# DLRM forward pass: embedding lookup, pairwise interaction and three-layer top network

A Trainium2 kernel in raw Bass, and a series of changes to it. Each change is traced through the code, then its result is given.

The batch is processed in `NT` tiles of 128 samples. The gather queue fetches most embedding rows with indirect DMAs into `rows`, while the smallest tables are loaded whole and their rows are selected on the tensor engine by matmuls with the one-hot matrices in `hot`. For each tile the tensor engine transposes the gathered rows, multiplies each sample's 27 vectors among themselves (`interact`) and runs three dense layers; the layers trail the interaction, so tile t overlaps with tiles t - 1 and t - 2. The vector and scalar engines split the copies out of PSUM into `vT`, `z_sb`, `h1_sb`, `h2_sb` and `y_sb`, and the sync engine loads tables and weights and stores the output. All order between engines comes from explicit semaphores that count finished steps (tiles, picks, groups) or DMA completions, while each engine runs its own instructions in program order.

## The inputs

The reference program's inputs, by name, type and shape:

~~~text
r_dense_x: float32 [512, 128]
ids: int32 [512, 26]
tbl_0: float32 [1250, 128]
tbl_1: float32 [125000, 128]
tbl_2: float32 [1000, 128]
tbl_3: float32 [1000, 128]
tbl_4: float32 [1250, 128]
tbl_5: float32 [1000, 128]
tbl_6: float32 [1250, 128]
tbl_7: float32 [12500, 128]
tbl_8: float32 [1000, 128]
tbl_9: float32 [1250, 128]
tbl_10: float32 [1250, 128]
tbl_11: float32 [12500, 128]
tbl_12: float32 [12500, 128]
tbl_13: float32 [1000, 128]
tbl_14: float32 [1000, 128]
tbl_15: float32 [12500, 128]
tbl_16: float32 [1250, 128]
tbl_17: float32 [1000, 128]
tbl_18: float32 [1250, 128]
tbl_19: float32 [1000, 128]
tbl_20: float32 [12500, 128]
tbl_21: float32 [1250, 128]
tbl_22: float32 [1250, 128]
tbl_23: float32 [1250, 128]
tbl_24: float32 [12500, 128]
tbl_25: float32 [1250, 128]
W_top1: float32 [479, 512]
b_top1: float32 [512]
W_top2: float32 [512, 256]
b_top2: float32 [256]
W_top3: float32 [256, 1]
~~~

## The kernel

This version passes the check below.

~~~python
import concourse.bass as bass
from concourse import mybir
from contextlib import ExitStack
ALU = mybir.AluOpType
ACT = mybir.ActivationFunctionType
F32 = mybir.dt.float32
F32R = mybir.dt.float32r
I32 = mybir.dt.int32
U32 = mybir.dt.uint32
P = 128
BANK = 512
NF = 26
NV = NF + 1
HALF = NV // 2
SLOT = 32
SLOTS = P // SLOT
GT = 4
SHARED = SLOTS - 1
ALONE = NV - 2 * SHARED * GT
TG = 4
QB = 16
WARM = 23
EARLY = 8
LATE = 2
def feature_order(n_rows):
    by_size = sorted(range(NF), key=lambda f: n_rows[f])
    early, late = by_size[:EARLY], by_size[EARLY:EARLY + LATE]
    gathered = [f for f in range(NF) if f not in early + late]
    return gathered, late, early
def lower_column(r, g):
    return 1 + SHARED * g + r if r < SHARED else HALF * g
def has_upper(r, c, a):
    return r < SHARED and (a < c or a > c + HALF)
def dlrm_tower(nc, xT, ids, ids_rows, tables, upper, w1, w1x, b1, w2, b2, w3, out):
    B = ids.shape[0]
    D = xT.shape[0]
    N1, N2 = w2.shape
    C1, C2 = N1 // P, N2 // P
    NT = B // P
    QN = P // SLOTS
    QH = QN // QB
    gathered_f, late_f, early_f = feature_order([a.shape[0] for a in tables])
    GF = gathered_f + late_f
    PF = early_f + late_f
    NPF = len(PF)
    NG = len(gathered_f)
    entry = [LATE + i for i in range(EARLY)] + list(range(LATE))
    DENSE = NPF
    def groups(n):
        return [range(a, min(a + TG, n)) for a in range(0, n, TG)]
    GROUPS_0, GROUPS = groups(NG + LATE), groups(NG)
    LAST = len(GROUPS) - 1
    AFTER_PICK = {EARLY - 1 - len(GROUPS_0) + k: k for k in range(len(GROUPS_0))}
    L1_AFTER = {1: (0,), 2:(1,2), LAST: (3,), }
    assert C1 == 4 and C2 == 2
    W_AFTER = EARLY - 1
    AHEAD = 4
    KP = 125
    PLACES = [tables[f].shape[0] // KP for f in PF]
    R_MAX = max(PLACES)
    assert all(KP * r == tables[f].shape[0] for r, f in zip(PLACES, PF))
    assert len(set(PLACES[:EARLY])) == 1 and len(set(PLACES[EARLY:])) <= 1
    HOTS = [sum(r - 1 for r in PLACES[:i]) for i in range(NPF)]
    assert D == P and QB * NV <= BANK and B <= BANK
    ctx = ExitStack()
    with ctx:
        def sb(name, shape, dt=F32):
            return ctx.enter_context(nc.sbuf_tensor(name, shape, dt))
        def pb(name, shape):
            return ctx.enter_context(nc.psum_tensor(name, shape, F32))
        def sem(name):
            return ctx.enter_context(nc.semaphore(name))
        ident = sb("ident", [P, P])
        row_id = [sb(f"row_id{s}", [KP, R_MAX], I32) for s in range(2)]
        minus_row = [sb(f"minus_row{s}", [KP, 1]) for s in range(2)]
        apart = sb("apart", [KP, 2, B])
        idx = sb("idx", [P, NT, NF], I32)
        picks = sb("picks", [KP, NPF, B], I32)
        tbl = sb("tbl", [KP, AHEAD, R_MAX, D])
        tbl_hi = sb("tbl_hi", [KP, 2, R_MAX, D], F32R)
        tbl_lo = sb("tbl_lo", [KP, 2, R_MAX, D], F32R)
        hot = [sb(f"hot{i}", [KP, R_MAX, B], F32R) for i in range(2)]
        px = sb("px", [D, NPF + 1, B])
        w1_sb = sb("w1_sb", [P, GT, N1])
        w1x_sb = sb("w1x_sb", [D, N1])
        w2_sb = sb("w2_sb", [P, C1, N2])
        w3_sb = sb("w3_sb", [P, C2])
        b1_sb = sb("b1_sb", [P, C1])
        b2_sb = sb("b2_sb", [P, C2])
        rows = sb("rows", [P, NG + LATE, D])
        upper_sb = sb("upper_sb", [P, GT], I32)
        vT = sb("vT", [D, P, NV])
        z_sb = sb("z_sb", [P, GT, P])
        h1_sb = sb("h1_sb", [P, C1, P])
        h2_sb = sb("h2_sb", [P, C2, P])
        y_sb = sb("y_sb", [P, NT])
        tr_ps = [pb(f"tr_ps{i}", [P, TG, P]) for i in range(2)]
        z_ps = pb("z_ps", [P, QH, BANK])
        h1_ps = [pb(f"h1_ps{s}", [P, BANK]) for s in range(2)]
        h2_ps = [pb(f"h2_ps{m}", [P, BANK]) for m in range(C2)]
        y_ps = h2_ps[0][:, P:P + 1]
        ids_loaded = sem("ids_loaded")
        picks_loaded = [sem(f"picks_loaded{i}") for i in range(NPF)]
        tbl_loaded = [sem(f"tbl_loaded{i}") for i in range(NPF)]
        w_loaded = sem("w_loaded")
        x_loaded = sem("x_loaded")
        ident_zero = sem("ident_zero")
        ident_made = sem("ident_made")
        row_id_made = sem("row_id_made")
        z_cleared = sem("z_cleared")
        hi_made = sem("hi_made")
        lo_made = sem("lo_made")
        minus_row_made = sem("minus_row_made")
        hot_made = sem("hot_made")
        apart_made = sem("apart_made")
        last_hot_made = sem("last_hot_made")
        picked = sem("picked")
        pick_kept = sem("pick_kept")
        gathered = [sem(f"gathered{k}") for k in range(len(GROUPS_0))]
        transposed = [sem(f"transposed{k}") for k in range(len(GROUPS_0))]
        vt_copied = [sem(f"vt_copied{k}") for k in range(len(GROUPS_0))]
        px_placed = sem("px_placed")
        z_made = [sem(f"z_made{h}") for h in range(QH)]
        lower_moved = [[sem(f"lower_moved{h}_{j}") for j in range(SLOTS)] for h in range(QH)]
        z_moved = sem("z_moved")
        h1_made = [sem(f"h1_made{c}") for c in range(C1)]
        h1_kept = [sem(f"h1_kept{c}") for c in range(C1)]
        h2_made = [sem(f"h2_made{m}") for m in range(C2)]
        h2_kept = [sem(f"h2_kept{m}") for m in range(C2)]
        y_made = sem("y_made")
        y_kept = sem("y_kept")
        stored = sem("stored")
        N_W = 7
        block = ctx.enter_context(nc.Block())
        def pick_cols(i):
            return slice(0 if i < EARLY else P, B)
        @block.sync
        def _(sp):
            sp.dma_start(idx[:, :, :], ids.rearrange("(p t) f -> p t f", t=NT)).then_inc(ids_loaded, 16)
            for i, f in enumerate(PF):
                sp.dma_start(picks[:, i, :], ids_rows[i:i + 1, :].broadcast_to([KP, B])).then_inc(picks_loaded[i], 16)
                if i >= AHEAD:
                    sp.wait_ge(hi_made, i - AHEAD + 1)
                    sp.wait_ge(lo_made, i - AHEAD + 1)
                sp.dma_start(tbl[:, i % AHEAD, 0:PLACES[i], :], tables[f].rearrange("(p r) d -> p r d", p=KP))\
                    .then_inc(tbl_loaded[i], 16)
            sp.dma_start(px[:, DENSE, :], xT).then_inc(x_loaded, 16)
            sp.wait_ge(hi_made, W_AFTER)
            for dst, src in ((upper_sb, upper), (b1_sb, b1), (b2_sb, b2), (w3_sb, w3), (w1x_sb, w1x), (w1_sb, w1),
                             (w2_sb, w2.rearrange("(c p) n -> p c n", p=P))):
                sp.dma_start(dst[:], src).then_inc(w_loaded, 16)
            sp.wait_ge(y_kept, NT)
            sp.dma_start(out.rearrange("(p t) o -> p (t o)", t=NT), y_sb[:, :]).then_inc(stored, 16)
            sp.wait_ge(stored, 16)
        @block.gpsimd
        def _(pool):
            for s in range(2):
                pool.iota(row_id[s][:, :], [[1, R_MAX]], base=0, channel_multiplier=PLACES[-s]).then_inc(row_id_made, 1)
            pool.wait_ge(ident_zero, 1)
            pool.affine_select(out=ident[:, :], in_=ident[:, :], compare_op=ALU.not_equal, fill=1.0,
                               base=0, pattern=[[-1, P]], channel_multiplier=1).then_inc(ident_made, 1)
            pool.wait_ge(ids_loaded, 16)
            for t in range(NT):
                for k, group in enumerate(GROUPS if t else GROUPS_0):
                    if t:
                        pool.wait_ge(transposed[k], t)
                    for u in group:
                        pool.indirect_dma_start(
                            rows[:, u, :], None, tables[GF[u]],
                            bass.IndirectOffsetOnAxis(idx[:, t, GF[u]:GF[u] + 1].bitcast(U32), 0),
                        ).then_inc(gathered[k], 16)
        @block.tensor
        def _(pe):
            def pick(i):
                R, cols = PLACES[i], pick_cols(i)
                acc = h1_ps[i % 2][:, cols]
                if i >= 2:
                    pe.wait_ge(pick_kept, i - 1)
                pe.wait_ge(hi_made, i + 1)
                for r in range(R):
                    if r < R - 1:
                        pe.wait_ge(hot_made, HOTS[i] + r + 1)
                    else:
                        pe.wait_ge(last_hot_made, i + 1)
                    nc.tensor.matmul(acc, tbl_hi[:, i % 2, r, :], hot[i % 2][:, r, cols], start=(r == 0), stop=False)
                pe.wait_ge(lo_made, i + 1)
                for r in range(R):
                    last = nc.tensor.matmul(acc, tbl_lo[:, i % 2, r, :], hot[i % 2][:, r, cols],
                                            start=False, stop=(r == R - 1))
                last.then_inc(picked, 1)
            def transpose(t, k, of_tile, before):
                pe.wait_ge(gathered[k], 16 * (len(GROUPS_0[k]) + t * len(GROUPS[k])) if before else 16 * len(of_tile[k]))
                if k >= 2:
                    pe.wait_ge(vt_copied[k - 2], t + 1)
                elif before:
                    pe.wait_ge(vt_copied[max(j for j in range(len(before)) if j % 2 == k)], t)
                for i, u in enumerate(of_tile[k]):
                    last = nc.tensor.transpose(tr_ps[k % 2][:, i, :], rows[:, u, :], ident[:, :])
                last.then_inc(transposed[k], 1)
            def interact(t, of_tile):
                for k in range(len(of_tile)):
                    pe.wait_ge(vt_copied[k], t + 1)
                pe.wait_ge(px_placed, t + 1)
                for q in range(QN):
                    for j in range(SLOTS):
                        v = vT[:, QN * j + q, :]
                        c = NV * (q % QB)
                        last = nc.tensor.matmul(z_ps[SLOT * j:SLOT * j + NV, q // QB, c:c + NV], v, v,
                                                start=True, stop=True)
                    if q % QB == QB - 1:
                        last.then_inc(z_made[q // QB], 1)
            def layer1(t, chunks):
                for c in chunks:
                    n = slice(P * c, P * c + P)
                    acc = h1_ps[c % 2][:, P * (c // 2):P * (c // 2) + P]
                    if c >= 2:
                        pe.wait_ge(h1_kept[c - 2], t + 1)
                    nc.tensor.matmul(acc, w1x_sb[:, n], px[:, DENSE, bass.ds(P * t, P)], start=True, stop=False)
                    if c == 0:
                        pe.wait_ge(z_moved, t + 1)
                    for g in range(GT):
                        last = nc.tensor.matmul(acc, w1_sb[:, g, n], z_sb[:, g, :], start=False, stop=(g == GT - 1))
                    last.then_inc(h1_made[c], 1)
            def layer2(t):
                for m in range(C2):
                    for c in range(C1):
                        if m == 0:
                            pe.wait_ge(h1_kept[c], t + 1)
                        last = nc.tensor.matmul(h2_ps[m][:, 0:P], w2_sb[:, c, P * m:P * m + P],
                                                h1_sb[:, c, :], start=(c == 0), stop=(c == C1 - 1))
                    last.then_inc(h2_made[m], 1)
            def layer3(t):
                for m in range(C2):
                    pe.wait_ge(h2_kept[m], t + 1)
                    last = nc.tensor.matmul(y_ps, h2_sb[:, m, :], w3_sb[:, m:m + 1],
                                            start=(m == 0), stop=(m == C2 - 1))
                last.then_inc(y_made, 1)
            pe.wait_ge(ident_made, 1)
            for i in range(WARM):
                nc.tensor.transpose(tr_ps[0][:, i % TG, :], ident[:, :], ident[:, :])
            for i in range(EARLY):
                pick(i)
                if i in AFTER_PICK:
                    transpose(0, AFTER_PICK[i], GROUPS_0, None)
            for k in range(2):
                transpose(1, k, GROUPS, GROUPS_0)
            interact(0, GROUPS_0)
            for i in range(EARLY, NPF):
                pick(i)
            def step(t, first):
                for k in range(len(GROUPS)):
                    if not (first and k < 2):
                        transpose(t, k, GROUPS, GROUPS)
                    if k == 1 and first:
                        pe.wait_ge(w_loaded, 16 * N_W)
                        pe.wait_ge(pick_kept, NPF)
                    elif k == 1:
                        layer3(t - 2)
                    if k in L1_AFTER:
                        layer1(t - 1, L1_AFTER[k])
                interact(t, GROUPS)
                layer2(t - 1)
            step(1, True)
            with pe.Fori(2, NT) as t:
                step(t, False)
            layer1(NT - 1, (0,))
            layer3(NT - 2)
            layer1(NT - 1, (1, 2, 3))
            layer2(NT - 1)
            layer3(NT - 1)
        def copy_group(eng, copy, t, k, of_tile):
            eng.wait_ge(transposed[k], t + 1)
            g = of_tile[k]
            copy(vT[:, :, g[0]:g[-1] + 1].rearrange("d p f -> d f p"), tr_ps[k % 2][:, 0:len(g), :])\
                .then_inc(vt_copied[k], 1)
        def z_part(h, j, r, upper):
            n = GT if r < SHARED else ALONE
            c = lower_column(r, 0) + upper * HALF
            stride = lower_column(r, 1) - lower_column(r, 0)
            src = z_ps[SLOT * j:SLOT * j + NV, h, 0:QB * NV]\
                .rearrange("f (q g) -> f g q", g=NV)[:, c:c + stride * (n - 1) + 1:stride]
            at = QN * j + QB * h
            dst = z_sb[SLOT * r:SLOT * r + NV, 0:n, at:at + QB]
            return dst, src
        @block.vector
        def _(dve):
            copy = nc.vector.tensor_copy
            def keep_h1(t, c):
                dve.wait_ge(h1_made[c], t + 1)
                nc.vector.tensor_scalar(h1_sb[:, c, :], h1_ps[0][:, P * (c // 2):P * (c // 2) + P], b1_sb[:, c:c + 1],
                                        0.0, ALU.add, ALU.max).then_inc(h1_kept[c], 1)
            def place_upper(t):
                for h in range(QH):
                    for j in range(SLOTS):
                        dve.wait_ge(w_loaded, 16 * N_W)
                        dve.wait_ge(lower_moved[h][j], t + 1)
                        for r in range(SHARED):
                            dst, src = z_part(h, j, r, True)
                            mask = upper_sb[SLOT * r:SLOT * r + NV, :].unsqueeze(2).broadcast_to([NV, GT, QB])
                            last = nc.vector.copy_predicated(dst, mask, src)
                last.then_inc(z_moved, 1)
            nc.vector.memset(ident[:, :], 0.0).then_inc(ident_zero, 1)
            nc.vector.memset(z_sb[:, :, :], 0.0).then_inc(z_cleared, 1)
            dve.wait_ge(row_id_made, 2)
            for s in range(2):
                R = PLACES[-s]
                nc.vector.tensor_scalar(minus_row[s][:, :], row_id[s][:, R - 1:R], -1.0, None, ALU.mult)\
                    .then_inc(minus_row_made, 1)
            for i in range(NPF):
                R, cols = PLACES[i], pick_cols(i)
                dve.wait_ge(picks_loaded[i], 16)
                if i >= 2:
                    dve.wait_ge(picked, i - 1)
                for r in range(R - 1):
                    nc.vector.tensor_scalar(hot[i % 2][:, r, cols], picks[:, i, cols], row_id[i >= EARLY][:, r:r + 1], None,
                                            ALU.is_equal).then_inc(hot_made, 1)
                dve.wait_ge(hi_made, i + 1)
                nc.vector.tensor_tensor(tbl_lo[:, i % 2, 0:R, :], tbl[:, i % AHEAD, 0:R, :], tbl_hi[:, i % 2, 0:R, :].bitcast(F32),
                                        ALU.subtract).then_inc(lo_made, 1)
            dve.wait_ge(z_made[QH - 1], 1)
            copy_group(dve, copy, 1, 0, GROUPS)
            place_upper(0)
            def step(t, first):
                if not first:
                    copy_group(dve, copy, t, 0, GROUPS)
                keep_h1(t - 1, 0)
                copy_group(dve, copy, t, 2, GROUPS)
                keep_h1(t - 1, 2)
                for k in range(4, len(GROUPS), 2):
                    copy_group(dve, copy, t, k, GROUPS)
                place_upper(t)
            step(1, True)
            with dve.Fori(2, NT) as t:
                step(t, False)
            for c in (0, 2):
                keep_h1(NT - 1, c)
        @block.scalar
        def _(act):
            def copy(dst, src):
                return nc.scalar.activation(dst, src, ACT.Copy)
            def place_px(t):
                copy(vT[:, :, NG:NV].rearrange("d p f -> d f p"), px[:, :, bass.ds(P * t, P)]).then_inc(px_placed, 1)
            def move_lower(t):
                for h in range(QH):
                    act.wait_ge(z_made[h], t + 1)
                    for j in range(SLOTS):
                        for r in range(SLOTS):
                            dst, src = z_part(h, j, r, False)
                            last = copy(dst, src)
                        last.then_inc(lower_moved[h][j], 1)
            def keep_h1(t, c):
                act.wait_ge(h1_made[c], t + 1)
                nc.scalar.activation(h1_sb[:, c, :], h1_ps[1][:, P * (c // 2):P * (c // 2) + P], ACT.Relu,
                                     bias=b1_sb[:, c:c + 1]).then_inc(h1_kept[c], 1)
            def keep_h2(t):
                for m in range(C2):
                    act.wait_ge(h2_made[m], t + 1)
                    nc.scalar.activation(h2_sb[:, m, :], h2_ps[m][:, 0:P], ACT.Relu,
                                         bias=b2_sb[:, m:m + 1]).then_inc(h2_kept[m], 1)
            def keep_y(t):
                act.wait_ge(y_made, t + 1)
                copy(y_sb[:, bass.ds(t, 1)], y_ps).then_inc(y_kept, 1)
            def keep_pick(i):
                act.wait_ge(picked, i + 1)
                if i < EARLY:
                    first = copy(vT[:, :, NG + entry[i]], h1_ps[i % 2][:, 0:P])
                    if i == EARLY - 1:
                        first.then_inc(px_placed, 1)
                copy(px[:, entry[i], pick_cols(i)], h1_ps[i % 2][:, pick_cols(i)]).then_inc(pick_kept, 1)
                if i in AFTER_PICK:
                    copy_group(act, copy, 0, AFTER_PICK[i], GROUPS_0)
            def prepare_pick(i):
                R, cols, s = PLACES[i], pick_cols(i), int(i >= EARLY)
                act.wait_ge(tbl_loaded[i], 16)
                if i >= 2:
                    act.wait_ge(picked, i - 1)
                copy(tbl_hi[:, i % 2, 0:R, :], tbl[:, i % AHEAD, 0:R, :]).then_inc(hi_made, 1)
                act.wait_ge(picks_loaded[i], 16)
                act.wait_ge(minus_row_made, s + 1)
                nc.scalar.activation(apart[:, i % 2, cols], picks[:, i, cols], ACT.Abs, bias=minus_row[s][:, :])\
                    .then_inc(apart_made, 1)
                act.wait_ge(apart_made, i + 1)
                nc.scalar.activation(hot[i % 2][:, R - 1, cols], apart[:, i % 2, cols], ACT.Relu, bias=1.0, scale=-1.0)\
                    .then_inc(last_hot_made, 1)
            for i in range(EARLY):
                prepare_pick(i)
                if i >= 2:
                    keep_pick(i - 2)
            act.wait_ge(x_loaded, 16)
            copy(vT[:, :, NF], px[:, DENSE, 0:P])
            for i in range(EARLY, NPF):
                keep_pick(i - 2)
                prepare_pick(i)
            for i in range(NPF - 2, EARLY):
                keep_pick(i)
            act.wait_ge(z_cleared, 1)
            move_lower(0)
            for i in range(max(NPF - 2, EARLY), NPF):
                keep_pick(i)
            act.wait_ge(pick_kept, NPF)
            act.wait_ge(w_loaded, 16 * N_W)
            def step(t, layer3_due):
                copy_group(act, copy, t, 1, GROUPS)
                if layer3_due:
                    keep_y(t - 2)
                place_px(t)
                keep_h1(t - 1, 1)
                copy_group(act, copy, t, 3, GROUPS)
                keep_h1(t - 1, 3)
                move_lower(t)
                keep_h2(t - 1)
            step(1, False)
            with act.Fori(2, NT) as t:
                step(t, True)
            keep_y(NT - 2)
            for c in (1, 3):
                keep_h1(NT - 1, c)
            keep_h2(NT - 1)
            keep_y(NT - 1)
def kernel(**inputs):
    import numpy as np
    import concourse.bacc as bacc
    from concourse.bass_utils import run_bass_kernel_spmd
    nc = bacc.Bacc("TRN2", target_bir_lowering=False, num_devices=1)
    arrays = {}
    def dram(name, a):
        arrays[name] = np.ascontiguousarray(a)
        return nc.dram_tensor(name, a.shape, mybir.dt.from_np(a.dtype), kind="ExternalInput").ap()
    x = np.asarray(inputs["r_dense_x"])
    ids = np.asarray(inputs["ids"])
    tables = [np.asarray(inputs[f"tbl_{i}"]) for i in range(NF)]
    W1 = np.asarray(inputs["W_top1"])
    NT = x.shape[0] // P
    gathered, late, early = feature_order([a.shape[0] for a in tables])
    order = gathered + late + early + [NF]
    pair = {fg: n for n, fg in enumerate(zip(*(i.tolist() for i in np.triu_indices(NV, k=1))))}
    w1 = np.zeros((P, GT, W1.shape[1]), W1.dtype)
    upper = np.zeros((P, GT), np.int32)
    left = dict(pair)
    for g in range(GT):
        for r in range(SLOTS if g < ALONE else SHARED):
            for a in range(NV):
                c = lower_column(r, g)
                at = SLOT * r + a, g
                upper[at] = has_upper(r, c, a)
                c += HALF * upper[at]
                n = left.pop((min(order[a], order[c]), max(order[a], order[c])), None)
                if n is not None:
                    w1[at] = W1[n]
    assert not left
    def by_tile(a):
        return a.reshape(a.shape[0], P, NT).transpose(0, 2, 1).reshape(a.shape)
    args = [dram("xT", by_tile(x.T)), dram("ids", ids), dram("ids_rows", by_tile(ids.T[early + late])),
            [dram(f"tbl_{i}", a) for i, a in enumerate(tables)],
            dram("upper", upper), dram("w1", w1), dram("w1x", W1[len(pair):]),
            dram("b1", np.asarray(inputs["b_top1"]).reshape(-1, P).T),
            dram("w2", np.asarray(inputs["W_top2"])),
            dram("b2", np.asarray(inputs["b_top2"]).reshape(-1, P).T),
            dram("w3", np.asarray(inputs["W_top3"]).reshape(-1, P).T)]
    out = nc.dram_tensor("y", (x.shape[0], 1), F32, kind="ExternalOutput").ap()
    dlrm_tower(nc, *args, out)
    return run_bass_kernel_spmd(nc, [arrays], core_ids=[0]).results[0]["y"]
~~~

## The check

Each version is built for the chip and then run in the instruction-level simulator with its race detector on. The run must end, and the outputs must be finite and agree with the reference within bounds. A version can fail by a data race (a PSUM bank conflict among them), a semaphore race, a deadlock, NaN or inf, wrong values, a read of memory that it has not written, or a refusal by the build. The simulator fills memory that was never written with NaN and refuses most reads of bytes that still belong to an earlier tile.

## Change 1, to the kernel above

~~~diff
--- before.py
+++ after.py
@@ -87,7 +87,7 @@
         w3_sb = sb("w3_sb", [P, C2])
         b1_sb = sb("b1_sb", [P, C1])
         b2_sb = sb("b2_sb", [P, C2])
-        rows = sb("rows", [P, NG + LATE, D])
+        rows = [sb(f"rows{s}", [P, NG + LATE, D]) for s in range(2)]
         upper_sb = sb("upper_sb", [P, GT], I32)
         vT = sb("vT", [D, P, NV])
         z_sb = sb("z_sb", [P, GT, P])
@@ -116,7 +116,7 @@
         last_hot_made = sem("last_hot_made")
         picked = sem("picked")
         pick_kept = sem("pick_kept")
-        gathered = [sem(f"gathered{k}") for k in range(len(GROUPS_0))]
+        gathered = [[sem(f"gathered{s}_{k}") for k in range(len(GROUPS_0))] for s in range(2)]
         transposed = [sem(f"transposed{k}") for k in range(len(GROUPS_0))]
         vt_copied = [sem(f"vt_copied{k}") for k in range(len(GROUPS_0))]
         px_placed = sem("px_placed")
@@ -162,13 +162,13 @@
             pool.wait_ge(ids_loaded, 16)
             for t in range(NT):
                 for k, group in enumerate(GROUPS if t else GROUPS_0):
-                    if t:
-                        pool.wait_ge(transposed[k], t)
+                    if t >= 2:
+                        pool.wait_ge(transposed[k], 1 if t == 2 else t)
                     for u in group:
                         pool.indirect_dma_start(
-                            rows[:, u, :], None, tables[GF[u]],
+                            rows[t == 1][:, u, :], None, tables[GF[u]],
                             bass.IndirectOffsetOnAxis(idx[:, t, GF[u]:GF[u] + 1].bitcast(U32), 0),
-                        ).then_inc(gathered[k], 16)
+                        ).then_inc(gathered[t == 1][k], 16)
         @block.tensor
         def _(pe):
             def pick(i):
@@ -189,13 +189,15 @@
                                             start=False, stop=(r == R - 1))
                 last.then_inc(picked, 1)
             def transpose(t, k, of_tile, before):
-                pe.wait_ge(gathered[k], 16 * (len(GROUPS_0[k]) + t * len(GROUPS[k])) if before else 16 * len(of_tile[k]))
+                s = int(before is GROUPS_0)
+                looped = before is GROUPS
+                pe.wait_ge(gathered[s][k], 16 * ((t - 1) * len(GROUPS[k]) + len(GROUPS_0[k])) if looped else 16 * len(of_tile[k]))
                 if k >= 2:
                     pe.wait_ge(vt_copied[k - 2], t + 1)
                 elif before:
                     pe.wait_ge(vt_copied[max(j for j in range(len(before)) if j % 2 == k)], t)
                 for i, u in enumerate(of_tile[k]):
-                    last = nc.tensor.transpose(tr_ps[k % 2][:, i, :], rows[:, u, :], ident[:, :])
+                    last = nc.tensor.transpose(tr_ps[k % 2][:, i, :], rows[s][:, u, :], ident[:, :])
                 last.then_inc(transposed[k], 1)
             def interact(t, of_tile):
                 for k in range(len(of_tile)):
@@ -250,7 +252,7 @@
             def step(t, first):
                 for k in range(len(GROUPS)):
                     if not (first and k < 2):
-                        transpose(t, k, GROUPS, GROUPS)
+                        transpose(t, k, GROUPS, GROUPS_0 if first else GROUPS)
                     if k == 1 and first:
                         pe.wait_ge(w_loaded, 16 * N_W)
                         pe.wait_ge(pick_kept, NPF)
~~~

The change gives `rows` and `gathered` two sets each, puts tile 1's gathers in the second set, and relaxes the `transposed` waits on the gather queue. Two things are to be checked: whether `transpose` picks the set and `gathered` threshold of its own tile's gathers, and whether `transposed[k]` at 1 guarantees that tile 0's group in `rows[0]` has been read before tile 2 overwrites it.

`LATE = 2` leaves 16 gathered features, so `GROUPS` holds four groups of 4 and `GROUPS_0` holds those four and a group of 2. For k below 4, tiles 0, 2 and 3 each add 64 to `gathered[0][k]`, and tile 1 alone adds 64 to `gathered[1][k]`. `s = int(before is GROUPS_0)` is 1 only in tile 1's calls, whose threshold is 16 * 4 = 64. Tile 0 passes `None` and waits for its own count on set 0. The loop passes `GROUPS` and waits for 128 at t = 2 and 192 at t = 3; `B <= BANK` allows no further tile. Set and count fit in every call.

Tile 0's transpose of group k is the first to increment `transposed[k]`, and the Trainium skill, "TensorE: Matmul & The Clock Gate", states that matmuls start and complete in program order. A count of 1 therefore means that `rows[0]` has been read for that group. It also means that the wait for 64 has passed, so tile 2's increments cannot stand in for tile 0's. Tile 3 waits for 3, which covers tile 2's read.

Verdict: it passes the check.

Result: the version passed the check.

## Change 2, to the kernel above

This one passes the check and is taken as given; a later change starts from it.

~~~diff
--- before.py
+++ after.py
@@ -21,7 +21,7 @@
 QB = 16
 WARM = 23
 EARLY = 8
-LATE = 2
+LATE = 1
 def feature_order(n_rows):
     by_size = sorted(range(NF), key=lambda f: n_rows[f])
     early, late = by_size[:EARLY], by_size[EARLY:EARLY + LATE]
@@ -51,7 +51,7 @@
     GROUPS_0, GROUPS = groups(NG + LATE), groups(NG)
     LAST = len(GROUPS) - 1
     AFTER_PICK = {EARLY - 1 - len(GROUPS_0) + k: k for k in range(len(GROUPS_0))}
-    L1_AFTER = {1: (0,), 2:(1,2), LAST: (3,), }
+    L1_AFTER = {1: (0,), 2: (1, 2), LAST: (3,)}
     assert C1 == 4 and C2 == 2
     W_AFTER = EARLY - 1
     AHEAD = 4
@@ -98,7 +98,7 @@
         z_ps = pb("z_ps", [P, QH, BANK])
         h1_ps = [pb(f"h1_ps{s}", [P, BANK]) for s in range(2)]
         h2_ps = [pb(f"h2_ps{m}", [P, BANK]) for m in range(C2)]
-        y_ps = h2_ps[0][:, P:P + 1]
+        y_ps = h2_ps[1][:, P:P + NT]
         ids_loaded = sem("ids_loaded")
         picks_loaded = [sem(f"picks_loaded{i}") for i in range(NPF)]
         tbl_loaded = [sem(f"tbl_loaded{i}") for i in range(NPF)]
@@ -149,7 +149,7 @@
             for dst, src in ((upper_sb, upper), (b1_sb, b1), (b2_sb, b2), (w3_sb, w3), (w1x_sb, w1x), (w1_sb, w1),
                              (w2_sb, w2.rearrange("(c p) n -> p c n", p=P))):
                 sp.dma_start(dst[:], src).then_inc(w_loaded, 16)
-            sp.wait_ge(y_kept, NT)
+            sp.wait_ge(y_kept, 1)
             sp.dma_start(out.rearrange("(p t) o -> p (t o)", t=NT), y_sb[:, :]).then_inc(stored, 16)
             sp.wait_ge(stored, 16)
         @block.gpsimd
@@ -221,8 +221,8 @@
                     for g in range(GT):
                         last = nc.tensor.matmul(acc, w1_sb[:, g, n], z_sb[:, g, :], start=False, stop=(g == GT - 1))
                     last.then_inc(h1_made[c], 1)
-            def layer2(t):
-                for m in range(C2):
+            def layer2(t, parts=range(C2)):
+                for m in parts:
                     for c in range(C1):
                         if m == 0:
                             pe.wait_ge(h1_kept[c], t + 1)
@@ -232,7 +232,8 @@
             def layer3(t):
                 for m in range(C2):
                     pe.wait_ge(h2_kept[m], t + 1)
-                    last = nc.tensor.matmul(y_ps, h2_sb[:, m, :], w3_sb[:, m:m + 1],
+                for m in range(C2):
+                    last = nc.tensor.matmul(y_ps[:, bass.ds(t, 1)], h2_sb[:, m, :], w3_sb[:, m:m + 1],
                                             start=(m == 0), stop=(m == C2 - 1))
                 last.then_inc(y_made, 1)
             pe.wait_ge(ident_made, 1)
@@ -357,9 +358,6 @@
                     act.wait_ge(h2_made[m], t + 1)
                     nc.scalar.activation(h2_sb[:, m, :], h2_ps[m][:, 0:P], ACT.Relu,
                                          bias=b2_sb[:, m:m + 1]).then_inc(h2_kept[m], 1)
-            def keep_y(t):
-                act.wait_ge(y_made, t + 1)
-                copy(y_sb[:, bass.ds(t, 1)], y_ps).then_inc(y_kept, 1)
             def keep_pick(i):
                 act.wait_ge(picked, i + 1)
                 if i < EARLY:
@@ -399,24 +397,23 @@
                 keep_pick(i)
             act.wait_ge(pick_kept, NPF)
             act.wait_ge(w_loaded, 16 * N_W)
-            def step(t, layer3_due):
+            def step(t):
                 copy_group(act, copy, t, 1, GROUPS)
-                if layer3_due:
-                    keep_y(t - 2)
                 place_px(t)
                 keep_h1(t - 1, 1)
                 copy_group(act, copy, t, 3, GROUPS)
                 keep_h1(t - 1, 3)
                 move_lower(t)
                 keep_h2(t - 1)
-            step(1, False)
+            step(1)
             with act.Fori(2, NT) as t:
-                step(t, True)
-            keep_y(NT - 2)
+                step(t)
             for c in (1, 3):
                 keep_h1(NT - 1, c)
+            act.wait_ge(y_made, NT - 1)
             keep_h2(NT - 1)
-            keep_y(NT - 1)
+            act.wait_ge(y_made, NT)
+            copy(y_sb[:, :], y_ps).then_inc(y_kept, 1)
 def kernel(**inputs):
     import numpy as np
     import concourse.bacc as bacc
~~~

## Change 3, on top of change 2

This one passes the check and is taken as given; some later changes start from it.

~~~diff
--- before.py
+++ after.py
@@ -264,10 +264,10 @@
             step(1, True)
             with pe.Fori(2, NT) as t:
                 step(t, False)
-            layer1(NT - 1, (0,))
+            layer1(NT - 1, range(C1))
+            layer2(NT - 1, (0,))
             layer3(NT - 2)
-            layer1(NT - 1, (1, 2, 3))
-            layer2(NT - 1)
+            layer2(NT - 1, (1,))
             layer3(NT - 1)
         def copy_group(eng, copy, t, k, of_tile):
             eng.wait_ge(transposed[k], t + 1)
@@ -358,6 +358,9 @@
                     act.wait_ge(h2_made[m], t + 1)
                     nc.scalar.activation(h2_sb[:, m, :], h2_ps[m][:, 0:P], ACT.Relu,
                                          bias=b2_sb[:, m:m + 1]).then_inc(h2_kept[m], 1)
+            def keep_y(t):
+                act.wait_ge(y_made, t + 1)
+                copy(y_sb[:, bass.ds(t, 1)], y_ps).then_inc(y_kept, 1)
             def keep_pick(i):
                 act.wait_ge(picked, i + 1)
                 if i < EARLY:
~~~

## Change 4, on top of change 1

~~~diff
--- before.py
+++ after.py
@@ -51,7 +51,7 @@
     GROUPS_0, GROUPS = groups(NG + LATE), groups(NG)
     LAST = len(GROUPS) - 1
     AFTER_PICK = {EARLY - 1 - len(GROUPS_0) + k: k for k in range(len(GROUPS_0))}
-    L1_AFTER = {1: (0,), 2:(1,2), LAST: (3,), }
+    L1_AFTER = {1: (0, ), 2:(1,), LAST: (2,3)}
     assert C1 == 4 and C2 == 2
     W_AFTER = EARLY - 1
     AHEAD = 4
~~~

The change moves `layer1` chunk 2 from after group 2 to after group `LAST`, where it is issued together with chunk 3. Two things are to be checked: whether the waits among `layer1`, `transpose`, `keep_h1` and `copy_group` form no cycle in the new order, and whether each chunk's earlier tenant of its `h1_ps` bank has been read before the chunk is written.

`LAST` is 3 with four groups, so the keys 1, 2 and 3 are distinct and chunks 0, 1, 2 and 3 are each issued once. Chunk 2 waits for `h1_kept[0]`; the vector engine gives it after its copy of group 0, using `h1_made[0]` from k = 1. Chunk 3 waits for `h1_kept[1]`; the scalar engine gives it after its copy of group 1, using `h1_made[1]` from k = 2. In the vector engine's `step`, only `place_upper` follows `keep_h1(t - 1, 2)`, and on each of the two engines the step's `copy_group` calls precede its `keep_h1` of chunk 2 or 3. The `vt_copied` waits of `transpose` and `interact` in that step thus do not depend on the delayed chunk, and no circle forms.

Chunks 0 and 2 share `h1_ps[0]`, and chunks 1 and 3 share `h1_ps[1]`. The waits just named show the first tenant read before the second is written. Before the next tile's chunk 0, `layer2(t - 1)` has awaited all four `h1_kept`. For tile 0, `pe.wait_ge(pick_kept, NPF)` clears the picks from both banks. Chunk 2 still precedes `interact(t)`, so `z_sb` is not refilled under it.

Verdict: it passes the check.

Result: the version passed the check.

## Change 5, on top of change 4

~~~diff
--- before.py
+++ after.py
@@ -252,7 +252,7 @@
             def step(t, first):
                 for k in range(len(GROUPS)):
                     if not (first and k < 2):
-                        transpose(t, k, GROUPS, GROUPS_0 if first else GROUPS)
+                        transpose(t, k, GROUPS, GROUPS)
                     if k == 1 and first:
                         pe.wait_ge(w_loaded, 16 * N_W)
                         pe.wait_ge(pick_kept, NPF)
~~~

In the tensor engine's `step`, the `before` argument of `transpose` becomes `GROUPS` for the first step as well as for the loop. Two things are to be checked: whether tile 1's groups from 2 on are read from the `rows` buffer into which they were gathered, and whether the `gathered` semaphore and threshold awaited there show that those gathers have landed.

Tile 1's gathers go to `rows[t == 1]`, which is `rows[1]`, and increment `gathered[1][k]`. In `transpose`, `s = int(before is GROUPS_0)` selects the buffer. With `before` now `GROUPS`, the first step computes s = 0 and `looped` true, so groups 2 and 3 of tile 1 are read from `rows[0]`. That buffer holds tile 0's rows, and tile 2's gathers are its next writer.

The threshold becomes 16 * ((1 - 1) * 4 + 4) = 64 on `gathered[0][k]`, which tile 0's four gathers supply. It says nothing about tile 1's gathers, which count on the other set. Nor does it order the read against tile 2: those gathers wait only for `transposed[k]` at 1, and tile 0's own transpose of group 2 has already given that. They may then write the group-2 rows of `rows[0]` and lift `gathered[0][2]` past 64, to 80 with the first of them, while tile 1's transpose reads the same rows. No wait separates the two, so this is a data race on `rows[0]`; whichever tile's rows are read, they are not tile 1's.

Verdict: it fails with a data race.

Result: the version failed with a data race.

~~~text
RaceCondition: Single-core race (core 0)
READ(rows0) without proper synchronization with prior op WRITE(rows0) that updates gathered0_2 to 80, but this READ only waited on gathered0_2 >= 64. The prior op is SDMA packets on SWDGE queue 0 (qPoolDynamic) engines 0,1,2,3,4,5,6,7,8,9,10,11,12,13,14,15 (#42 on engine 0).
Prior Instruction I-237 :  PL DMACopy out=[dt.float32@rows0_set+1024:[[2304, 128], [1, 128]]] in=[dt.float32@tbl_16_set:[[128, 1250], [1, 128]], dt.uint32@idx_set+68:[[104, 128], [1, 1]], R[Pool_last_index_235]] queue=qPoolDynamic mode=Copy oob_is_err=True cce_op=AluOpType.bypass single_packet=False ant_dge_precooked=False  update:S[gathered0_2]+=16
[cut]
~~~

## Change 6, on top of change 3

~~~diff
--- before.py
+++ after.py
@@ -232,7 +232,6 @@
             def layer3(t):
                 for m in range(C2):
                     pe.wait_ge(h2_kept[m], t + 1)
-                for m in range(C2):
                     last = nc.tensor.matmul(y_ps[:, bass.ds(t, 1)], h2_sb[:, m, :], w3_sb[:, m:m + 1],
                                             start=(m == 0), stop=(m == C2 - 1))
                 last.then_inc(y_made, 1)
@@ -358,9 +357,6 @@
                     act.wait_ge(h2_made[m], t + 1)
                     nc.scalar.activation(h2_sb[:, m, :], h2_ps[m][:, 0:P], ACT.Relu,
                                          bias=b2_sb[:, m:m + 1]).then_inc(h2_kept[m], 1)
-            def keep_y(t):
-                act.wait_ge(y_made, t + 1)
-                copy(y_sb[:, bass.ds(t, 1)], y_ps).then_inc(y_kept, 1)
             def keep_pick(i):
                 act.wait_ge(picked, i + 1)
                 if i < EARLY:
~~~

The change merges the two loops of `layer3`, so each matmul follows the wait on its own `h2_kept[m]`, and deletes the definition of `keep_y`. Two things are to be checked: whether no call of `keep_y` remains, and whether `keep_h2` has finished reading `h2_ps[1]` before the first `layer3` matmul writes `y_ps` in that bank.

The scalar block defines `keep_y` but calls it nowhere: `step` does not use it, and after the loop one `copy(y_sb[:, :], y_ps).then_inc(y_kept, 1)` produces the output. Deleting the definition removes no instruction, so this place holds.

`y_ps` is `h2_ps[1][:, P:P + NT]`, so both `layer3` matmuls write the `h2_ps[1]` bank on all 128 partitions. `keep_h2` handles m = 0 and then m = 1; only the second activation reads `h2_ps[1]`, and it signals `h2_kept[1]`. In the merged loop the m = 0 matmul follows the wait on `h2_kept[0]` alone, and that count rises just as the scalar engine moves on to m = 1. The tensor engine's other waits do not help: `transpose(t, 1, ...)` awaits `vt_copied[3]` of tile t - 1, and the scalar engine makes that copy before `keep_h2(t - 2)`.

The write to `y_ps` and the read of `h2_ps[1]` are therefore unordered in one bank. Their columns differ, but the Trainium skill, "PSUM — Partial Sum Buffer", states that two engines in the same bank and quadrant at once collide even on disjoint columns.

Verdict: it fails with a data race.

Result: the version failed with a data race.

~~~text
PsumBankConflict: PSUM bank conflict (core 0): PE WRITE(h2_ps1) and the earlier Activation READ(h2_ps1) both use PSUM bank 7, partitions 0-31, and nothing orders them: the earlier instruction is Activation instruction #121 and engine PE is only synchronized with Activation instructions through #120. Two engines may not access one 2048-byte PSUM bank within the same 32-partition quadrant at the same time, reads included and whether or not their bytes overlap (here partitions 0-127 on Activation and 0-127 on PE): the bank is one single-ported RAM per partition and the hardware does not arbitrate. On trn2 the NEFF runs to completion and NRT reports TRAINIUM_NC_ERROR_TYPE_PSUM_COLLISION (NRT_EXEC_COMPLETED_WITH_ERR, code 1004), a colliding read can return corrupted data and a colliding Activation or DVE write is mostly dropped; measured for every pairing of a PE write, an Activation read or write and a DVE read or write in one block, clean across quadrants and across banks. Order the two with a semaphore wait, or put them on different banks. (neuron-cc's scheduler fences such pairs, in a pass concourse does not run; Tile serializes the accesses to each PSUM bank.)
[cut]
~~~

## Change 7, on top of change 3

~~~diff
--- before.py
+++ after.py
@@ -358,9 +358,6 @@
                     act.wait_ge(h2_made[m], t + 1)
                     nc.scalar.activation(h2_sb[:, m, :], h2_ps[m][:, 0:P], ACT.Relu,
                                          bias=b2_sb[:, m:m + 1]).then_inc(h2_kept[m], 1)
-            def keep_y(t):
-                act.wait_ge(y_made, t + 1)
-                copy(y_sb[:, bass.ds(t, 1)], y_ps).then_inc(y_kept, 1)
             def keep_pick(i):
                 act.wait_ge(picked, i + 1)
                 if i < EARLY:
@@ -413,7 +410,6 @@
                 step(t)
             for c in (1, 3):
                 keep_h1(NT - 1, c)
-            act.wait_ge(y_made, NT - 1)
             keep_h2(NT - 1)
             act.wait_ge(y_made, NT)
             copy(y_sb[:, :], y_ps).then_inc(y_kept, 1)
~~~

The change deletes the definition of `keep_y` and the scalar engine's wait for `y_made` to reach `NT - 1` ahead of `keep_h2(NT - 1)`. Two things are to be checked: whether the final copy reads `y_ps` only after every `layer3` has written its column, and whether `layer3(NT - 2)` has read both halves of `h2_sb` before `keep_h2(NT - 1)` overwrites them.

The final copy stands behind `act.wait_ge(y_made, NT)`. `layer3` increments `y_made` once per tile on its last matmul, so `NT` means that every column of `y_ps` has been written. That place holds without the deleted line, and `keep_y` was called nowhere.

After the loop the tensor engine runs `layer2(NT - 1, (0,))`, then `layer3(NT - 2)`, then `layer2(NT - 1, (1,))`. `keep_h2(NT - 1)` writes `h2_sb[:, 0, :]` once `h2_made[0]` reaches `NT`, and that increment sits on the last matmul of the first of these three. `layer3(NT - 2)`, which reads `h2_sb[:, 0, :]` in its m = 0 matmul, comes after the increment. The waits that the scalar engine passes before, `h1_made[1]` and `h1_made[3]`, come from `layer1` and are earlier still. So the activation for m = 0 may overwrite the first half of `h2_sb` while the matmul reads it.

The second half is safe, since `h2_made[1]` reaches `NT` only after `layer3(NT - 2)`. The first half is a data race on `h2_sb`.

Verdict: it fails with a data race.

Result: the version failed with a data race.

~~~text
RaceCondition: Single-core race (core 0)
WRITE(h2_sb) without proper synchronization with prior op READ(h2_sb) which is PE instruction #865, but this WRITE is only synchronized with PE instructions through #864.
Prior Instruction I-1223 :  PE Matmult wait:S[h2_kept1]>=3 out=[dt.float32@h2_ps1_set+130:[[512, 128], [1, 1]]] in=[dt.float32@w3_sb_set:[[2, 128], [1, 1]], dt.float32@h2_sb_set:[[256, 128], [1, 128]]] start_tensor_calc=True stop_tensor_calc=False tile_size=(128, 128) tile_position=(0, 0) 
Current Instruction I-1754 : ACT Activation wait:S[h2_made0]>=4 out=[dt.float32@h2_sb_set:[[256, 128], [1, 128]]] in=[dt.float32@h2_ps0_set:[[512, 128], [1, 128]], dt.float32@b2_sb_set:[[2, 128], [1, 1]], 1, 0] func=ActivationFunctionType.Relu  update:S[h2_kept0]++1
~~~
